# A change to a kernel

A Trainium2 kernel in raw Bass. Each change is traced through the code before it is run; then its result is given, and at the end why.

## The inputs

From the reference program:

~~~python
kernel_name = 'mk_seq_postln_d1_jaxref_r4_d14bf5'
~~~

The reference program's inputs, by name, type and shape:

~~~text
L0_attn_x: float32 [2, 4096, 256]
L0_attn_Wq: float32 [256, 256]
L0_attn_bq: float32 [256]
L0_attn_Wk: float32 [256, 256]
L0_attn_bk: float32 [256]
L0_attn_Wv: float32 [256, 256]
L0_attn_bv: float32 [256]
L0_attn_Wo: float32 [256, 256]
L0_attn_bo: float32 [256]
L0_ffn_W_r: float32 [256, 256]
L0_ffn_W_k: float32 [256, 256]
L0_ffn_W_v: float32 [256, 256]
L0_ffn_mu_r: float32 [256]
L0_ffn_mu_k: float32 [256]
~~~

## The kernel

This version passes the check below. Parts that the changes do not touch are left out, as marked.

~~~python
from contextlib import ExitStack
import concourse.bass as bass
from concourse import mybir
F32 = mybir.dt.float32
BF16 = mybir.dt.bfloat16
F16 = mybir.dt.float16
I32 = mybir.dt.int32
ALU = mybir.AluOpType
ACT = mybir.ActivationFunctionType
NB, L, D, H, DH = 2, 4096, 256, 16, 16
NT = L // 128
U = max(1, min(512, int(0.6 * 512)))
# ... lines 13 to 16 left out
KORD = [0, 1, 0, 1]
QORD = [0, 0, 1, 1]
# ... lines 19 to 157 left out
                    if n in (8, 7, 6, 4, 2, 0):
                        yield step
                        step = []
            yield step
    tail = [False]
    done = set()
    for step in project(0, (0,), True):
        plan.extend(step)
    def background():
        yield from project(0, (1,), False)
        done.add("p0")
        yield from values(0)
        yield from project(1, (0, 1), False)
        done.add("p1")
        while not {0, 1, 2} <= done:
            yield None
        yield from values(1)
        done.add("v1")
        yield from feed(0, False)
    def attention():
        for g in range(len(GROUPS)):
            while ("s", g) not in done or state["open"] or (g == G1 and "v1" not in done):
                yield None
            spare.remove("P")
            yield from attend(g, tail)
            spare.append("P")
            done.add(g)
    def selection():
        for g in range(len(GROUPS)):
            while ("c", g) not in done or "p1" not in done:
                yield None
            yield from select(g, tail)
            done.add(("s", g))
    back, att, sel = background(), attention(), selection()
    plan.append(("head", 0))
    for n in range(NB * H):
        if n + 1 < NB * H:
            while n + 1 == 8 and "p0" not in done or n + 1 >= 16 and "p1" not in done:
                plan.extend(next(back))
            plan.append(("head", n + 1))
        for p in range(NP):
            plan.append(("main", n * NP + p))
            plan.extend(next(sel, None) or [])
            step = next(att, None)
            if step is None:
                step = next(back, None)
            plan.extend(step or [])
        if n + 1 in HEAD0:
            g = HEAD0.index(n + 1) - 1
            plan.append(("cap", g))
            done.add(("c", g))
    tail[0] = True
    plan.append(("tail",))
    spare += ["D00", "D01", "D10", "D11"]
    while not set(range(len(GROUPS))) <= done:
        s = next(sel, None)
        plan.extend(s or [])
        for _ in range(1 if s else 2):
            plan.extend(next(att, None) or next(back, None) or [])
    for step in back:
        plan.extend(step)
    spare += ["C0", "C1"]
    for step in feed(1, True):
        plan.extend(step)
    return plan
def attention_rwkv(nc, x, Wq, bq, Wk, bk, Wv, bv, Wo, bo, W_r, W_k, W_v, mu_r, mu_k, out):
    ctx = ExitStack()
    with ctx:
        def sb(name, shape, dt=F32):
            return ctx.enter_context(nc.sbuf_tensor(name, shape, dt))
        def sem(name):
            return ctx.enter_context(nc.semaphore(name))
        QSC = nc.dram_tensor("QSC", [NB, 2, D, L], F16, kind="Internal").ap()
        KTC = nc.dram_tensor("KTC", [NB, 2, D, L], F16, kind="Internal").ap()
        KSC = nc.dram_tensor("KSC", [NB, 2, 2, D, L // 2], F16, kind="Internal").ap()
        QN, AO = ([nc.dram_tensor(f"{n}{b}", [L, w], F32, kind="Internal").ap() for b in range(NB)]
                  for n, w in (("QN", H * (DH + 1)), ("AO", D)))
        IDX = nc.dram_tensor("IDX", [len(GROUPS), 8, 384], I32, kind="Internal").ap()
        QNr, AOr = ([v.rearrange("n (h d) -> (n h) d", d=d) for v in vs] for vs, d in ((QN, DH + 1), (AO, DH)))
        XT = sb("XT", [128, 8192])
# ... lines 238 to 245 stand in the diff
        E = [sb(f"E{i}", [128, U]) for i in range(NE)]
        EH = [E[i][:].bitcast(BF16).rearrange("p (u w) -> p u w", w=2)[:, :, 1] for i in range(NE)]
        W2 = {n: sb("W_" + n, [128, 2, D]) for n in ("k", "o", "rT", "kT", "vT")}
        WH = {n: (sb(f"W{n}h", [128, 2, D], F16), sb(f"W{n}l", [128, 2, D], F16)) for n in ("k", "q", "v")}
        ident = sb("ident", [128, 128])
        identh = sb("identh", [128, 128], F16)
        onesb = sb("onesb", [128, 128], BF16)
        trib = sb("trib", [128, 128], BF16)
        cols = sb("cols", [128, 16])
        bvb = sb("bvb", [128, D])
        bob = sb("bob", [128, D])
        zero = sb("zero", [128, D])
        tokc = sb("tokc", [128, NT], F16)
        halfc = sb("halfc", [128, 1])
        xpart = sb("xpart", [128, 2, 8])
        xbar = sb("xbar", [128, 2])
        SCR = sb("SCR", [128, 8768])
        kf, kt = SCR[:, 0:1024], SCR[:, 5632:6656]
        sp2 = [[SCR[:, 2048 + 512 * (2 * i + s):2560 + 512 * (2 * i + s)].bitcast(F16) for s in range(2)]
               for i in range(2)]
        xin = [SCR[:, 5632 + 1024 * i:6656 + 1024 * i].rearrange("p (j c) -> p j c", j=4) for i in range(2)]
        qn = SCR[:, 7680:8768].rearrange("p (j h d) -> p j h d", j=8, d=DH + 1)
        OB = SCR[:, 0:2048].bitcast(F16).rearrange("p (a n) -> p a n", a=16)
        OA = SCR[:, 2048:4608].bitcast(F16).rearrange("p (a n) -> p a n", a=A_COLS)
        QG = SCR[:, 4608:5016].rearrange("p (k d) -> p k d", d=DH + 1)
        QST = SCR[:, 5400:6936].bitcast(F16).rearrange("p (k d) -> p k d", d=128)
        EL = [SCR[:, 6936 + 154 * i:7090 + 154 * i].bitcast(F16)[:, 0:U] for i in range(NE)]
        fa = sb("fa", [128, NT * 8], F16)
        fb = sb("fb", [128, NT * 8], F16)
        SPr = sb("SPr", [128, NT, 8, 2])
        SS = [sb(f"S{g}", [128, NT, n]) for g, (_, _, n) in enumerate(GROUPS)]
        slotf = sb("slotf", [128, NT, 8])
        msk = sb("msk", [128, NT, 8], BF16)
        msk2 = sb("msk2", [128, NT, 8], BF16)
        msk3 = sb("msk3", [128, NT, 8], BF16)
        cand = sb("cand", [128, 8], I32)
        vbit = sb("vbit", [128, 8], I32)
        need = sb("need", [128, 8])
        cntb = sb("cntb", [128, 8])
        sloti = sb("sloti", [128, NT, 8], I32)
        slb = sb("slb", [128, NT, 8], I32)
        hoff = sb("hoff", [A_COLS, 8, 16], I32)
        idw = sb("idw", [A_COLS, 8, 16], I32)
        idxs = [sb(f"idxs{i}", [128, 8, 3], I32) for i in range(len(GROUPS))]
        MH = sb("MH", [128, 24])
        QT = [sb(f"QT{i}", [128, 320], F16) for i in range(2)]
        OT = [sb(f"OT{i}", [2 * DH + 1, 384]) for i in range(2)]
        rec = sb("rec", [128, 3])
        osum = sb("osum", [128, 3, DH])
        OG = [sb(f"OG{i}", [128, 3, DH]) for i in range(2)]
        room = [0]
        def ff_tiles(count, w=D):
            tiles = [XT[:, room[0] + w * i:room[0] + w * (i + 1)] for i in range(count)]
            room[0] += w * count
            return tiles
        fx, fao, fh, fx1, fr = ff_tiles(3), ff_tiles(3), ff_tiles(2), ff_tiles(4), ff_tiles(2)
        faT, fm0, fm1, fk, fk2 = ([c.rearrange("p (k n) -> p k n", k=2) for c in ff_tiles(2)] for _ in range(5))
        fmp = [c.rearrange("p (k n) -> p k n", k=2) for c in ff_tiles(2)]
        x1T = [c.rearrange("p (k n) -> p k n", k=2) for c in ff_tiles(3, 258)]
        fo = [*ff_tiles(2), W2["k"][:, 0, :], W2["k"][:, 1, :]]
        fst = sb("fst", [128, 2, 6])
        fmv = sb("fmv", [128, 4, 2])
        frs = sb("frs", [128, 4, 2])
        CP = ctx.enter_context(nc.psum_tensor("CP", [128, 2, 512], F32))
        BP = ctx.enter_context(nc.psum_tensor("BP", [128, 512], F32))
        PV = ctx.enter_context(nc.psum_tensor("PV", [128, 512], F32))
        DP = ctx.enter_context(nc.psum_tensor("DP", [128, 2, 1024], F32))
        BANK = {"C0": CP[:, 0, :], "C1": CP[:, 1, :], "B": BP[:], "P": PV[:], "D0": DP[:, 0, :], "D1": DP[:, 1, :],
                "D00": DP[:, 0, 0:512], "D01": DP[:, 0, 512:1024], "D10": DP[:, 1, 0:512], "D11": DP[:, 1, 512:1024]}
        BQ, BK, MR, MK, SH, MR1, MK1, KB = (slice(2 * i, 2 * i + 2) for i in range(8))
        l_w, l_z, l_m, l_i, l_g, l_q = (sem(n) for n in ("l_w", "l_z", "l_m", "l_i", "l_g", "l_q"))
        l_x, l_s, l_k, l_o, l_a = ([sem(f"{n}{i}") for i in range(2)] for n in ("l_x", "l_s", "l_k", "l_o", "l_a"))
        l_f = [sem(f"l_f{i}") for i in range(3)]
        l_out = [sem(f"l_out{i}") for i in range(4)]
        consts, wsplit, zeroed, ffw_pe, ffw_act = (sem(n) for n in ("consts", "wsplit", "zeroed", "ffw_pe", "ffw_act"))
        q_act, q_dve, q_pool = sem("q_act"), sem("q_dve"), sem("q_pool")
        xt_pe, xt_act, xt_dve, kb_pe, kb_dve = (sem(n) for n in ("xt_pe", "xt_act", "xt_dve", "kb_pe", "kb_dve"))
        kp_pe, kp_act, kp_dve, kp_sum = (sem(n) for n in ("kp_pe", "kp_act", "kp_dve", "kp_sum"))
        s_hi, s_lo = sem("s_hi"), sem("s_lo")
        qp_pe, qp_act, qt_pe, qt_act, qn_z = (sem(n) for n in ("qp_pe", "qp_act", "qt_pe", "qt_act", "qn_z"))
        val_pe, val_act, val_dve = (sem(n) for n in ("val_pe", "val_act", "val_dve"))
        sc_c, sc_d, ab_full, rowmax, cap = (sem(n) for n in ("sc_c", "sc_d", "ab_full", "rowmax", "cap"))
        sel_cmp, sel_tree, sel_pe, sel_cnt, sel_m = (sem(n) for n in ("sel_cmp", "sel_tree", "sel_pe", "sel_cnt", "sel_m"))
        sel_sl, sel_f, sel_ob, sel_tk, sel_oa, sel_ix = (sem(n) for n in (
            "sel_sl", "sel_f", "sel_ob", "sel_tk", "sel_oa", "sel_ix"))
        arr, ah_pe, ah_act, s_pe, ex_act, el_g, el_d = (sem(n) for n in (
            "arr", "ah_pe", "ah_act", "s_pe", "ex_act", "el_g", "el_d"))
        pv_pe, ot_act, ot_pe, og_dve = (sem(n) for n in ("pv_pe", "ot_act", "ot_pe", "og_dve"))
        f_t0, f_at, f_xb, f_yp, f_y, f_s1, f_r1, f_x1 = (sem(n) for n in (
            "f_t0", "f_at", "f_xb", "f_yp", "f_y", "f_s1", "f_r1", "f_x1"))
        f_t1, f_x1T, f_fmp, f_mx, f_r, f_th, f_k, f_rl, f_sq = (sem(n) for n in (
            "f_t1", "f_x1T", "f_fmp", "f_mx", "f_r", "f_th", "f_k", "f_rl", "f_sq"))
        f_v, f_o1, f_o2, f_s2, f_r2, f_o3, f_z = (sem(n) for n in (
            "f_v", "f_o1", "f_o2", "f_s2", "f_r2", "f_o3", "f_z"))
        ctx.enter_context(nc.allow_non_contiguous_dma(reason="columns, indices and maxima are small"))
        plan = schedule()
        low = {}
        for token in plan:
            if token[0] == "st":
# ... lines 345 to 352 stand in the diff
            return next(g for g in range(len(GROUPS)) if HEAD0[g] <= n < HEAD0[g + 1])
        block = ctx.enter_context(nc.Block())
        @block.tensor
        def _(pe):
            owed = {}
            def claim(bank):
                banks = {"D0": ("D0", "D00", "D01"), "D1": ("D1", "D10", "D11"), "D00": ("D00", "D0"), "D01": ("D01", "D0"),
                         "D10": ("D10", "D1"), "D11": ("D11", "D1")}.get(bank, (bank,))
                for b in banks:
                    for s, v in owed.pop(b, ()):
                        pe.wait_ge(s, v)
                return BANK[bank]
            def transposes(o, n, src, idt, width=128):
                for i in range(n):
                    r = pe.transpose(o[:, width * i:width * i + 128], src(i), idt)
                return r
            def ffw():
                for i, n in enumerate(fraw):
                    src = fraw[n][0][:, 0:512].rearrange("p (k c) -> p k c", k=2)
                    o = claim("C%d" % (i % 2))
                    if i == 0:
                        pe.wait_ge(l_w, W_ALL)
                        pe.wait_ge(consts, 1)
                    r = transposes(o, 4, lambda q: src[:, q % 2, 128 * (q // 2):128 * (q // 2) + 128], ident[:])
                    r.then_inc(ffw_pe, 1)
                    owed["C%d" % (i % 2)] = ((ffw_act, i + 1),)
            def xt(b, c, k, bank):
                n = 16 * b + 2 * c + k + 1
                o = claim(bank)
                pe.wait_ge(l_x[c % 2], 64 * b + 16 * (c // 2 + 1))
                transposes(o, 4, lambda j: xin[c % 2][:, j, 128 * k:128 * k + 128], ident[:]).then_inc(xt_pe, 1)
                owed[bank] = ((xt_act, n), (xt_dve, n))
            def kbar(b, bank):
                o = claim(bank)
                pe.wait_ge(wsplit, 1)
                pe.wait_ge(kb_dve, 2 * b + 1)
                for h in range(2):
                    for k in range(2):
                        r = pe.matmul(o[:, h:h + 1], W2["k"][:, k, 128 * h:128 * h + 128], xbar[:, k:k + 1],
                                      start=k == 0, stop=k == 1)
                r.then_inc(kb_pe, 1)
                owed[bank] = ((kb_dve, 2 * b + 2),)
            def products(o, n, cs, ws, moving, part):
                xa, wi = ((XH, 0), (XL, 0), (XH, 1))[part]
                for k in range(2):
                    xv, wv = xa[:, k, cs], WH[n][wi][:, k, ws]
                    a, c = (wv, xv) if moving else (xv, wv)
                    r = pe.matmul(o, a, c, start=(part, k) == (0, 0), stop=(part, k) == (2, 1))
                return r
            def kmm(b, half, c, hi, part, bank):
                m = (2 * b + half) * 4 + c
                o = claim(bank)
                if (half, c, hi, part) == (0, 0, 1, 0):
                    pe.wait_ge(xt_dve, 16 * (b + 1))
                cc = c + 4 * hi
                r = products(o, "k", slice(512 * cc, 512 * cc + 512), slice(128 * half, 128 * half + 128), True, part)
                if part == 2:
                    r.then_inc(kp_pe, 1)
                    owed[bank] = ((kp_act, m + 1),) if hi else ((kp_dve, m + 1),)
            def qmm(b, half, c, j, part, bank):
                qm = (2 * b + half) * 4 + c
                o = claim(bank)
                pe.wait_ge(wsplit, 2)
                cc = 2 * c + j
                r = products(o, "q", slice(512 * cc, 512 * cc + 512), slice(128 * half, 128 * half + 128), True, part)
                if part == 2:
                    r.then_inc(qp_pe, 1)
                    owed[bank] = ((qp_act, 2 * qm + j + 1),)
            def qtr(b, half, c, j, bank):
                qm = (2 * b + half) * 4 + c
                o = claim(bank)
                pe.wait_ge(qp_act, 2 * qm + 2)
                transposes(o, 4, lambda q: kf[:, 128 * (4 * j + q):128 * (4 * j + q + 1)], ident[:]).then_inc(qt_pe, 1)
                owed[bank] = ((qt_act, 2 * qm + j + 1),)
            def val(b, t, bank):
                o = claim(bank)
                pe.wait_ge(xt_dve, 16 * (b + 1))
                pe.wait_ge(wsplit, 3)
                for part in range(3):
                    r = products(o[:, 0:D], "v", slice(128 * t, 128 * t + 128), slice(0, D), False, part)
                r.then_inc(val_pe, 1)
                owed[bank] = ((val_act, 32 * b + t + 1), (val_dve, 32 * b + t + 1))
            def main(p):
# ... lines 436 to 452 stand in the diff
                n = GROUPS[g][2]
                o = claim(bank)
                m1 = msk[:].rearrange("p t h -> p (t h)")[:, 0:NT * n].rearrange("p (t h) -> p t h", h=n)
                pe.wait_ge(sel_tree, 31 * g + r + 1)
                for j in range(4):
                    i = pe.matmul(o[:, 0:n], onesb[:], m1[:, j, :], start=j == 0, stop=j == 3)
                i.then_inc(sel_pe, 1)
                owed[bank] = ((sel_cnt, 31 * g + r + 1),)
            def masks(g):
                n = GROUPS[g][2]
                return [m[:].rearrange("p t h -> p (t h)")[:, 0:NT * n].rearrange("p (t h) -> p t h", h=n)
                        for m in (msk, msk2, msk3)]
            def need_(g, bank):
                n = GROUPS[g][2]
                o = claim(bank)
                pe.wait_ge(sel_m, 5 * g + 1)
                for j in range(NT):
                    i = pe.matmul(o[:, 0:n], onesb[:], masks(g)[0][:, j, :], start=j == 0, stop=j == NT - 1)
                i.then_inc(sel_pe, 1)
                owed[bank] = ((sel_m, 5 * g + 3),)
            def prefix(g, o, m):
                n = GROUPS[g][2]
                pe.matmul(o[:, 0:NT * n], trib[:], m, start=True, stop=False)
                for t in range(NT - 1):
                    i = pe.matmul(o[:, (t + 1) * n:NT * n], onesb[:],
                                  m[:, t:t + 1, :].broadcast_to([128, NT - 1 - t, n]), start=False, stop=t == NT - 2)
                return i
            def rank1(g, bank):
                o = claim(bank)
                pe.wait_ge(sel_m, 5 * g + 2)
                prefix(g, o, masks(g)[1]).then_inc(sel_pe, 1)
                owed[bank] = ((sel_m, 5 * g + 4),)
            def rank2(g, bank):
                o = claim(bank)
                pe.wait_ge(sel_m, 5 * g + 4)
                prefix(g, o, masks(g)[2]).then_inc(sel_pe, 1)
                owed[bank] = ((sel_m, 5 * g + 5),)
            def idx(g, h, bank):
                n = GROUPS[g][2]
                o = claim(bank)
                if h == 0:
                    pe.wait_ge(sel_tk, 16 * (g + 1))
                    pe.wait_ge(sel_oa, A_COLS * (g + 1))
                for j in range(NT):
                    i = pe.matmul(o[0:A_COLS, 0:16], OA[:, :, n * j + h], OB[:, :, n * j + h], start=j == 0,
                                  stop=j == NT - 1)
                i.then_inc(sel_pe, 1)
                owed[bank] = ((sel_ix, HEAD0[g] + h + 1),)
            def qt(g, hl, bank):
                hx = HEAD0[g] + hl
                o = claim(bank).bitcast(F16)
                pe.wait_ge(arr, 2 * g + (2 if hl else 1))
                for c, (a, w) in enumerate(CH[:2]):
                    pe.transpose(o[:, a:a + w], QST[0:w, 3 * hl + c, :], identh[0:w, 0:w])
                pe.transpose(o[:, 256:256 + CH[2][1] + 1], QST[0:52, 3 * hl + 2, :], identh[0:52, 0:52]).then_inc(ah_pe, 1)
                owed[bank] = ((ah_act, hx + 1),)
            def st(g, hl, kc, bank, on):
                hx = HEAD0[g] + hl
                o = claim(bank)
                if kc == 0:
                    pe.wait_ge(consts, 2)
                    pe.wait_ge(l_a[hx % 2], 64 * (hx // 2 + 1))
                    pe.wait_ge(ah_act, hx + 1)
                pe.matmul(o[:, 0:U], KA[hx % 2][0:KR, 128 * kc:128 * kc + 128], QT[hx % 2][0:KR, 0:U], start=True,
                          stop=True).then_inc(s_pe, 1)
                owed[bank] = ((ex_act, hx * NT + kc + 1),)
            def pv(g, hl, kc):
                hx = HEAD0[g] + hl
                a, h = hx * NT + kc, hx % H
                if kc == 0:
                    claim("P")
                    pe.wait_ge(val_dve, 32 * (hx // H + 1))
                on, count = low[a]
                pe.wait_ge(el_of[on], count)
                pe.matmul(PV[0:2 * DH + 1, 0:U], VS[:, kc, h, :], EH[a % NE], start=kc == 0, stop=False)
                pe.matmul(PV[0:2 * DH + 1, 0:U], VS[:, kc, h, :], EL[a % NE], start=False,
                          stop=kc == NT - 1).then_inc(pv_pe, 1)
                owed["P"] = ((ot_act, hx + 1),)
            def otr(g, hl, bank):
                hx = HEAD0[g] + hl
                o = claim(bank)
                pe.wait_ge(ot_act, hx + 1)
                for c in range(3):
                    r = pe.transpose(o[:, 64 * c:64 * c + 2 * DH + 1], OT[hx % 2][:, 128 * c:128 * c + 128],
                                     ident[0:2 * DH + 1, 0:2 * DH + 1])
                r.then_inc(ot_pe, 1)
                owed[bank] = ((og_dve, hx + 1),)
# ... lines 540 to 549 left out
            def f2(b, t, bank, late):
# ... lines 551 to 553 left out
                two(o, faT[k % 2], W2["o"]).then_inc(f_yp, 1)
# ... lines 555 to 561 left out
            def f6(b, t, bank, late):
# ... lines 563 to 567 left out
                two(o, fm0[k % 2], W2["rT"]).then_inc(f_r, 1)
                owed[bank] = ((f_th, k + 1),)
            def f6k(b, t, bank, late):
                k = NT * b + t
                o = claim(bank)
                for m in range(2):
                    for c in range(2):
                        r = pe.matmul(o[:, 128 * m:128 * m + 128], W2["kT"][:, c, 128 * m:128 * m + 128],
# ... lines 576 to 578 left out
            def f7(b, t, bank, late):
# ... lines 580 to 582 left out
                two(o, fk2[k % 2], W2["vT"]).then_inc(f_v, 1)
# ... lines 584 to 591 left out
        def _(act):
            seq = Seq(q_act)
            bank_of = {}
            def ffw():
                for i, n in enumerate(fraw):
                    act.wait_ge(ffw_pe, i + 1)
                    act.activation(W2[n][:].rearrange("p k c -> p (k c)"), BANK["C%d" % (i % 2)], ACT.Copy,
# ... lines 599 to 647 left out
            def main(p):
                for j in range(2):
                    after(act, rowmax, p - 2)
                    act.wait_ge(sc_c, 2 * p + j + 1)
# ... lines 652 to 657 left out
            def qt(g, hl, bank):
                hx = HEAD0[g] + hl
                after(act, s_pe, NT * (hx - 1))
                act.wait_ge(ah_pe, hx + 1)
                act.copy(QT[hx % 2][:, 0:U], BANK[bank].bitcast(F16)[:, 0:U]).then_inc(ah_act, 1)
# ... lines 663 to 667 left out
            def fin(g, hl):
                hx = HEAD0[g] + hl
                after(act, ot_pe, hx - 1)
                act.wait_ge(consts, 2)
                act.wait_ge(pv_pe, NT * (hx + 1))
                act.copy(OT[hx % 2][:, 0:U], PV[0:2 * DH + 1, 0:U]).then_inc(ot_act, 1)
# ... lines 674 to 678 left out
            def f4(b, t, bank, late):
# ... lines 680 to 687 left out
                if late:
                    act.wait_ge(q_act, q)
                    after(act, f_mx, k)
                    for m, cb in enumerate((MR1, MK1)):
# ... lines 692 to 715 left out
        def _(dve):
# ... lines 717 to 722 left out
            def kbar(b, bank):
                q = seq.mark(dve.reduce_sum(xbar[:], xpart[:], mybir.AxisListType.X))
                dve.wait_ge(q_dve, q)
                dve.tensor_scalar(xbar[:], xbar[:], 1.0 / L, None, ALU.mult).then_inc(kb_dve, 1)
                dve.wait_ge(wsplit, 4)
# ... lines 728 to 872 left out
            def otr(g, hl, bank):
                hx = HEAD0[g] + hl
                sv = BANK[bank][:, 0:192].rearrange("p (c d) -> p c d", c=3)
                dve.wait_ge(ot_pe, hx + 1)
                after(dve, og_dve, hx)
# ... lines 878 to 882 left out
                after(dve, l_o[hx % 2], 48 * (hx // 2))
                dve.tensor_tensor(OG[hx % 2][:], osum[:], rec[:].unsqueeze(2).broadcast_to([128, 3, DH]),
# ... lines 885 to 911 left out
            def f5(b, t, late):
                if late:
# ... lines 914 to 919 left out
                    for m, ca in enumerate((MR, MK)):
# ... lines 921 to 956 left out
        def _(pool):
# ... lines 958 to 960 left out
            def setup():
# ... lines 962 to 972 left out
                pool.iota(tokc[:], pattern=[[128, NT]], base=-L // 2, channel_multiplier=1,
# ... lines 974 to 977 left out
                pool.memset(KA[0][64:128, :], MC)
                q = seq.mark(pool.memset(KA[1][64:128, :], MC))
# ... lines 980 to 982 left out
                for n, sc in (("k", WS / 2), ("q", WS), ("v", WS)):
                    w, (wh, wl) = wraw[n], WH[n]
                    pool.wait_ge(q_pool, seq.mark(pool.tensor_scalar(w, w, sc, 0.0, ALU.mult, ALU.add)))
                    pool.wait_ge(q_pool, seq.mark(pool.tensor_copy(wh[:], w)))
                    pool.tensor_tensor(wl[:], w, wh[:], ALU.subtract).then_inc(wsplit, 1)
# ... lines 988 to 990 left out
                pool.tensor_scalar(cols[:, MK1], cols[:, MK], -1.0, 1.0, ALU.mult, ALU.add).then_inc(wsplit, 1)
# ... lines 992 to 1023 left out
            def slots(g):
# ... lines 1025 to 1030 left out
                pool.wait_ge(q_pool, seq.mark(pool.iota(hoff[:], pattern=[[1, 8], [0, 16]],
                                                        base=16 * (L // 2) + GROUPS[g][1], channel_multiplier=0)))
# ... lines 1033 to 1048 left out
            def gath(g, h):
# ... lines 1050 to 1055 left out
                for c, (_, w) in enumerate(CH):
# ... lines 1057 to 1060 left out
            def arrange(g, ha, hb):
                a = slice(3 * ha, 3 * hb)
# ... lines 1063 to 1083 left out
            def put(g, hl):
                hx = HEAD0[g] + hl
                b, h = divmod(hx, H)
                i = hx % 2
                ixf = idxs[g][:].rearrange("p h c -> p (h c)")
                bv3 = bvb[:, DH * h:DH * h + DH].unsqueeze(1).broadcast_to([128, 3, DH])
                pool.wait_ge(og_dve, hx + 1)
                pool.wait_ge(q_pool, seq.mark(pool.tensor_tensor(OG[i][:], OG[i][:], bv3, ALU.add)))
                pool.wait_ge(l_z, 32)
                for c, (_, w) in enumerate(CH):
# ... lines 1094 to 1127 left out
            def f5(b, t, late):
# ... lines 1129 to 1135 left out
                for m, (ca, cb) in enumerate(((MR, MR1), (MK, MK1))):
# ... lines 1137 to 1139 left out
                                           ALU.mult, ALU.add)
                        i = pool.tensor_scalar(fm[:, c, :], cur[:, c, :], cols[:, ca.start + c:ca.start + c + 1], 0.0,
                                               ALU.mult, ALU.add)
                    pool.wait_ge(q_pool, seq.mark(i))
                    i = pool.tensor_tensor(fm, fm, fmp[m], ALU.add)
                i.then_inc(f_mx, 1)
            def f6k(b, t, bank, late):
                if not late:
                    k = NT * b + t
                    after(pool, f_v, k - 1)
                    pool.wait_ge(f_rl, k + 1)
                    pool.tensor_tensor(fk2[k % 2], fk[k % 2], fk[k % 2], ALU.mult).then_inc(f_sq, 1)
            def f7(b, t, bank, late):
                if not late:
                    k = NT * b + t
                    pool.wait_ge(f_o1, k + 1)
                    pool.tensor_tensor(fo[k % 4], fo[k % 4], fx1[k % 4], ALU.add).then_inc(f_o2, 1)
            def f8(b, t, late):
                k = NT * b + t
                after(pool, f_o3, k - 1)
                pool.wait_ge(f_s2, k + 1)
                rstd(2 + k % 2, late).then_inc(f_r2, 1)
            def f9(b, t, late):
                if not late:
                    k = NT * b + t
                    r = frs[:, 2 + k % 2, :]
                    pool.wait_ge(f_r2, k + 1)
                    pool.tensor_scalar(fo[k % 4], fo[k % 4], r[:, 0:1], r[:, 1:2], ALU.mult, ALU.add).then_inc(f_o3, 1)
            stages = dict(qzero=qzero, ksum=ksum, split=split, cmp=cmp, slots=slots, ob=ob, qgzero=qgzero, gath=gath, arr=arrange,
                          st=st, put=put, f1=f1, f2=f2, f3=f3, f5=f5, f6k=f6k, f7=f7, f8=f8, f9=f9)
            setup()
            for stage, *args in plan:
                if stage in stages:
                    stages[stage](*args)
        @block.sync
        def _(sp):
            def setup():
                for d, w in ((wraw["k"], Wk), (wraw["q"], Wq), (wraw["v"], Wv), (W2["o"][:], Wo)):
                    sp.dma_start(d, w.rearrange("(k p) n -> p k n", p=128)).then_inc(l_w, 16)
                for buf, w in fraw.values():
                    sp.dma_start(buf[:, 0:512].rearrange("p (k c) -> p k c", k=2),
                                 w.rearrange("(k p) c -> p k c", p=128)).then_inc(l_w, 16)
                for c, v in ((BQ, bq), (BK, bk), (MR, mu_r), (MK, mu_k)):
                    for k in range(2):
                        sp.dma_start(cols[:, c.start + k:c.start + k + 1],
                                     v[128 * k:128 * k + 128].unsqueeze(1)).then_inc(l_w, 16)
                for d, v in ((bvb, bv), (bob, bo)):
                    sp.dma_start(d[:], v.partition_broadcast(128)).then_inc(l_w, 16)
                sp.wait_ge(zeroed, 1)
                for b in range(NB):
                    sp.dma_start(AO[b].rearrange("(t p) c -> p t c", p=128),
                                 zero[:].unsqueeze(1).broadcast_to([128, NT, D])).then_inc(l_z, 16)
            def xload(b, c):
                if b and c < 2:
                    sp.wait_ge(xt_pe, 16 * b)
                    sp.wait_ge(s_lo, 24 * b)
                after(sp, xt_pe, 16 * b + 2 * (c - 1) if c >= 2 else 0)
                sp.dma_start(xin[c % 2], x[b][512 * c:512 * c + 512, :].rearrange("(j p) c -> p j c", p=128)).then_inc(
                    l_x[c % 2], 16)
            def split(k, src, b, half, c, fast):
                i = k % 2
                hs = slice(128 * half, 128 * half + 128)
                for m, s in enumerate((s_hi, s_lo)):
                    if src == "q":
                        o, v = QSC[b, m, hs, 1024 * c:1024 * c + 1024], sp2[i][m]
                    elif src == "kf":
                        o = KSC[b, m, :, hs, 512 * c:512 * c + 512].rearrange("m p n -> p m n")
                        v = sp2[i][m].rearrange("p (m n) -> p m n", m=2)
                    else:
                        o = KTC[b, m, hs, :].rearrange("p (m n) -> p m n", m=2)[:, :, 512 * c:512 * c + 512]
                        v = sp2[i][m].rearrange("p (m n) -> p m n", m=2)
                    sp.wait_ge(s, k + 1)
                    sp.dma_start(o, v).then_inc(l_s[i], 16)
            def qstore(b, half, c):
                qm = (2 * b + half) * 4 + c
                sp.wait_ge(qt_act, 2 * qm + 2)
                sp.dma_start(QN[b][1024 * c:1024 * c + 1024, 136 * half:136 * half + 136].rearrange("(j p) c -> p j c", p=128),
                             qn.rearrange("p j h d -> p j (h d)")).then_inc(l_q, 16)
            def head(n):
                b, h = divmod(n, H)
                i = n % 2
                hr = slice(16 * h, 16 * h + 16)
                after(sp, sc_d, NP * (n - 1))
# ... lines 1223 to 1236 stand in the diff
                sp.wait_ge(cap, g + 1)
                for h in range(n):
                    c0 = (h0 + h) * (DH + 1) + DH
                    sp.dma_start(QN[b][:, c0:c0 + 1].rearrange("(t p) o -> p t o", p=128), SS[g][:, :, h:h + 1]).then_inc(
                        l_m, 16)
            def ixdma(g):
                n = GROUPS[g][2]
                sp.wait_ge(sel_ix, HEAD0[g + 1])
                sp.dma_start(IDX[g, 0:n, 0:16 * A_COLS].rearrange("h (a b) -> a h b", b=16), idw[:, 0:n, :]).then_inc(l_i, 16)
                sp.wait_ge(l_i, 64 * g + 16)
                for c, (a0, w) in enumerate(CH):
                    sp.dma_start(idxs[g][0:w, 0:n, c], IDX[g, 0:n, a0:a0 + w].rearrange("h s -> s h")).then_inc(l_i, 16)
            def ka(g, hl):
                hx = HEAD0[g] + hl
# ... lines 1251 to 1256 stand in the diff
                k = NT * b + t
                i = k % 3
                if t == 0:
                    for s in l_o:
                        sp.wait_ge(s, 48 * (H // 2) * (b + 1))
                    sp.wait_ge(val_pe, NT * NB)
                    after(sp, f_o3, NT * b)
                after(sp, f_y, k - 2)
                after(sp, f_t0, k - 2)
                sp.dma_start(fx[i], x[b][128 * t:128 * t + 128, :]).then_inc(l_f[i], 16)
                sp.dma_start(fao[i], AO[b][128 * t:128 * t + 128, :]).then_inc(l_f[i], 16)
            def f9(b, t, late):
                k = NT * b + t
                sp.wait_ge(f_o3, k + 1)
                sp.dma_start(out[b, 128 * t:128 * t + 128, :], fo[k % 4]).then_inc(l_out[k % 4], 16)
            stages = dict(xload=xload, split=split, qstore=qstore, head=head, sel=sel, ixdma=ixdma, ka=ka, f0=f0, f9=f9)
            setup()
            for stage, *args in plan:
                if stage in stages:
                    stages[stage](*args)
            for s in l_out:
                sp.wait_ge(s, 16 * NB * NT // 4)
_INS = ['L0_attn_x', 'L0_attn_Wq', 'L0_attn_bq', 'L0_attn_Wk', 'L0_attn_bk', 'L0_attn_Wv', 'L0_attn_bv',
        'L0_attn_Wo', 'L0_attn_bo', 'L0_ffn_W_r', 'L0_ffn_W_k', 'L0_ffn_W_v', 'L0_ffn_mu_r', 'L0_ffn_mu_k']
def kernel(**inputs):
    import numpy as np
    import concourse.bacc as bacc
    from concourse.bass_utils import run_bass_kernel_spmd as run
    nc = bacc.Bacc("TRN2", target_bir_lowering=False, num_devices=1)
    arrays, args = {}, []
    for name in _INS:
        a = np.ascontiguousarray(inputs[name])
        arrays[f"in_{name}"] = a
        args.append(nc.dram_tensor(f"in_{name}", a.shape, F32, kind="ExternalInput").ap())
    out = nc.dram_tensor("out_0", (NB, L, D), F32, kind="ExternalOutput").ap()
    attention_rwkv(nc, *args, out)
    r = run(nc, [arrays], core_ids=[0])
    return r.results[0]["out_0"]
~~~

## The check

Each version is built for the chip and then run in the instruction-level simulator with its race detector on. The run must end, and the outputs must be finite and agree with the reference within bounds. A version can fail by a data race, a semaphore race, a deadlock, NaN or inf, wrong values, a read of memory that it has not written, or a refusal by the build. The simulator fills memory that was never written with NaN and refuses most reads of bytes that still belong to an earlier tile.

## Change 1, to the kernel above

~~~diff
--- before.py
+++ after.py
@@ -238,8 +238,9 @@
         XH = XT[:, 0:4096].bitcast(F16).rearrange("p (k n) -> p k n", k=2)
         XL = XT[:, 4096:8192].bitcast(F16).rearrange("p (k n) -> p k n", k=2)
         VS = sb("VS", [128, NT, H, 2 * DH + 1], F16)
-        KS = [sb(f"KS{i}", [128, 2, L // 4], F16) for i in range(2)]
-        QS = [sb(f"QS{i}", [128, L], F16) for i in range(2)]
+        KSQ = sb("KSQ", [128, 2, L // 2], F16)
+        QSQ = sb("QSQ", [128, L], F16)
+        KS, QS = ([v[64 * i:64 * i + 64] for i in range(2)] for v in (KSQ, QSQ))
         KA = [sb(f"KA{i}", [128, L], F16) for i in range(2)]
         AB = [sb(f"AB{i}", [128, 1024]) for i in range(3)]
         JK = [sb(f"JK{i}", [128, 1024], BF16) for i in range(2)]
@@ -345,8 +346,8 @@
                 a = (HEAD0[token[1]] + token[2]) * NT + token[3]
                 low[a] = (token[5], 1 + sum(on == token[5] for on, _ in low.values()))
         el_of = {"G": el_g, "D": el_d}
-        wraw = {"k": W2["k"][:], "q": QS[1][:, 0:1024].bitcast(F32).rearrange("p (k n) -> p k n", k=2),
-                "v": QS[1][:, 1024:2048].bitcast(F32).rearrange("p (k n) -> p k n", k=2)}
+        wraw = {"k": W2["k"][:], "q": KA[1][:, 0:1024].bitcast(F32).rearrange("p (k n) -> p k n", k=2),
+                "v": KA[1][:, 1024:2048].bitcast(F32).rearrange("p (k n) -> p k n", k=2)}
         fraw = {"rT": (AB[0], W_r), "kT": (AB[1], W_k), "vT": (AB[2], W_v)}
         W_ALL = 16 * (4 + 3 + 8 + 2)
         def group_of(n):
@@ -436,17 +437,16 @@
                 n, t, u = p // NP, p // 2 % NT, p % 2
                 i = n % 2
                 if p % NP == 0:
-                    pe.wait_ge(l_k[i], 256 * (n // 2 + 1))
-                rows = [slice(0, 64), slice(64, 128)]
-                qs = [QS[i][z, 128 * t:128 * t + 128] for z in rows]
-                for j, z in enumerate(rows):
+                    pe.wait_ge(l_k[i], 128 * (n // 2 + 1))
+                qs = QS[i][:, 128 * t:128 * t + 128]
+                ks = [KS[i][:, :, 1024 * u + 512 * j:1024 * u + 512 * j + 512] for j in range(2)]
+                for j in range(2):
                     o = claim("C%d" % j)
-                    pe.matmul(o, qs[j], KS[i][z, 1, 512 * u:512 * u + 512], start=True, stop=True).then_inc(sc_c, 1)
+                    pe.matmul(o, qs, ks[j][:, 1, :], start=True, stop=True).then_inc(sc_c, 1)
                     owed["C%d" % j] = ((ab_full, 2 * p + j + 1),)
                 o = claim("D%d" % u)
-                for j, z in enumerate(rows):
-                    r = pe.matmul(o[:, 512 * j:512 * j + 512], qs[j], KS[i][z, 0, 512 * u:512 * u + 512], start=True,
-                                  stop=True)
+                for j in range(2):
+                    r = pe.matmul(o[:, 512 * j:512 * j + 512], qs, ks[j][:, 0, :], start=True, stop=True)
                 r.then_inc(sc_d, 1)
                 owed["D%d" % u] = ((rowmax, p + 1),)
             def cnt(g, r, bank, copy):
@@ -1223,14 +1223,11 @@
                 if h % 8 == 0:
                     for s in l_s:
                         sp.wait_ge(s, 192 * (2 * b + h // 8 + 1))
-                if n == 1:
-                    sp.wait_ge(wsplit, 3)
-                for z in range(2):
-                    for r, m in enumerate(KORD):
-                        sp.dma_start(KS[i][64 * z + 16 * r:64 * z + 16 * r + 16, :, :],
-                                     KSC[b, m, :, hr, 1024 * z:1024 * z + 1024].rearrange("m p n -> p m n")).then_inc(l_k[i], 16)
-                    for r, m in enumerate(QORD):
-                        sp.dma_start(QS[i][64 * z + 16 * r:64 * z + 16 * r + 16, :], QSC[b, m, hr, :]).then_inc(l_k[i], 16)
+                for r, m in enumerate(KORD):
+                    sp.dma_start(KS[i][16 * r:16 * r + 16, :, :],
+                                 KSC[b, m, :, hr, :].rearrange("m p n -> p m n")).then_inc(l_k[i], 16)
+                for r, m in enumerate(QORD):
+                    sp.dma_start(QS[i][16 * r:16 * r + 16, :], QSC[b, m, hr, :]).then_inc(l_k[i], 16)
             def sel(g):
                 b, h0, n = GROUPS[g]
                 sp.wait_ge(l_q, 128 * (b + 1))
@@ -1251,6 +1248,8 @@
                 b, h = divmod(hx, H)
                 hr = slice(16 * h, 16 * h + 16)
                 after(sp, s_pe, NT * (hx - 1))
+                if hx == 1:
+                    sp.wait_ge(wsplit, 3)
                 for r, m in enumerate(KORD):
                     sp.dma_start(KA[hx % 2][16 * r:16 * r + 16, :], KTC[b, m, hr, :]).then_inc(l_a[hx % 2], 16)
             def f0(b, t, late):
~~~

### Trace

1. The diff, hunk by hunk.
- Hunk 1: four tensors `KS0/1` [128, 2, 1024] and `QS0/1` [128, 4096] become `KSQ` [128, 2, 2048] and `QSQ` [128, 4096], F16; slot i is partitions 64i to 64i+63.
- Hunk 2: `wraw["q"]` and `wraw["v"]` move from `QS[1]` to `KA[1][:, 0:1024]` and `KA[1][:, 1024:2048]`.
- Hunk 3: PE `main` waits `l_k[i] >= 128 * (n // 2 + 1)`; both j matmuls take the same 64 partitions; key columns become `1024 * u + 512 * j`; banks C0, C1, D0, D1.
- Hunk 4: SP `head` issues 8 DMAs instead of 16 and loses `sp.wait_ge(wsplit, 3)` at `n == 1`.
- Hunk 5: SP `ka` gains `sp.wait_ge(wsplit, 3)` at `hx == 1`.

2. Space and shapes. `KSQ` is 8192 bytes per partition, as `KS0` plus `KS1` were; `QSQ` is 8192 against 16384 before. SBUF use falls by 8 KiB. The K load writes [16, 2, 2048] from `KSC[b, m, :, hr, :]` rearranged to [16, 2, 2048]; the Q load is [16, 4096] on both sides. For i = 1 the operands start at partition 64, which the old `slice(64, 128)` also used. Each matmul writes 512 fp32 columns, one bank. Nothing printed is an illegal operand.

3. The `l_k` count. Each head makes 4 + 4 DMAs of 16, so 128. Head 0: `l_k[0]` reaches 128, wait 128. Head 1: `l_k[1]` 128, wait 128. Head 14: eighth use of slot 0, 1024, wait `128 * 8`. Head 31: `128 * 16 = 2048`. Can head n+2's increments fill head n's count? `after(sp, sc_d, NP * (n - 1))` holds head n's loads until head n-2's matmuls are complete, so one head per semaphore is in flight. The same line covers the overwrite of slot i, and head n+1 writes the other 64 partitions while head n is read.

4. Key columns. With p = 0..63 per head, t = p // 2 % 32, u = p % 2. Before, block j held KSC columns `1024 * j` onward, so (u, j) read column `1024j + 512u`: u = 0 read 0 and 1024, u = 1 read 512 and 1536. Now u = 0 reads 0 and 512, u = 1 reads 1024 and 1536; the last slice ends at 2048, in bounds. For each t all four blocks are still read, and C bank j and D half j still use the same block for m = 1 and m = 0. The row maxima are combined over u in lines that are left out; the printed lines show only a regrouping of the same blocks.

5. PSUM and row tiles. Before, j = 0 and j = 1 were different row tiles and wrote different banks (C0, C1; D halves of 512 columns each). Now all four matmuls of one p share a row tile. At a head boundary the row tile changes from 0 to 64, and does it then write a bank the other tile is writing? `claim("C%d" % j)` waits `ab_full >= 2 * p + j + 1` of the previous p, and `claim("D%d" % u)` waits `rowmax`, both raised by readers after the earlier write. The claims close it.

6. The removed wait. `wsplit >= 3` at head 1 kept the loads into `QS[1]` behind the pool's reads of the raw weights parked there. No raw weight lives in `QSQ` now, and `wraw["k"]` stays in `W2["k"]`. Its removal exposes nothing in the printed lines.

7. The new wait. `ka` with hx = 1 is the first to write `KA[1][16 * r:16 * r + 16, :]`, partitions 0 to 63. The pool's last read of `wraw["v"]` is `pool.tensor_tensor(wl[:], w, wh[:], ALU.subtract).then_inc(wsplit, 1)` on the third trip (k gives 1, q gives 2, v gives 3). The wait orders those DMAs after the reads, and `wsplit` comes from `setup`, so no cycle forms.

8. Other writers of `KA[1]`. The raw weights are [128, 2, 256] F32 views, so they cover all 128 partitions: `wraw["q"]` bytes 0 to 2047, `wraw["v"]` bytes 2048 to 4095 of each row. Pool `setup` holds `q = seq.mark(pool.memset(KA[1][64:128, :], MC))`, which writes partitions 64 to 127, bytes 0 to 8191. SP `setup` begins with `sp.dma_start(d, w.rearrange("(k p) n -> p k n", p=128)).then_inc(l_w, 16)` for `wraw["q"]` and `wraw["v"]`, with no wait ahead of them: the first SP wait, `sp.wait_ge(zeroed, 1)`, follows these DMAs. Two writers now share partitions 64 to 127, bytes 0 to 4095 of `KA[1]`.

9. Is the pair ordered? The DMA side waits on nothing, so the memset cannot be ordered before the loads. The only possible order is a pool wait ahead of the memset that covers `l_w`, directly or through another engine. The pool lines 962 to 972, 974 to 977 and 980 to 982 are left out, so the place of that wait is not visible. No printed line orders the two writes. The Trainium skill, page Trainium Architecture — The Big Picture, states that engines synchronize only through semaphores and that unsynchronized access to the same memory is a hazard. On the printed lines this is a write-write race at the start of the run.

10. The values, under either order. If the memset lands first, the DMAs put Wq and Wv over the constant, and the pool then scales them in place with `pool.tensor_scalar(w, w, sc, 0.0, ALU.mult, ALU.add)`. Rows 64 to 127 of `KA[1]`, F16 columns 0 to 2047, then hold fp32 bit patterns, and `ka` rewrites only rows 0 to 63. `st` reads `KA[hx % 2][0:KR, 128 * kc:128 * kc + 128]`; `KR` is left out, but any row above 63 for odd hx and kc = 0..15 is then junk that can decode as F16 NaN or inf. If the memset lands last, the split loop, which follows it in pool `setup`, reads the `MC` pattern as weights for half the partitions, and Q and V come out wrong. The diff neither moves the memset nor narrows it, so `MC` and the weights cannot both survive.

11. Weighing. Steps 2 to 7 close on printed lines, with the regrouping in step 4 resting partly on omitted code. The overlap of step 8 is certain on every schedule, and the version cannot give the right result. It is met in `setup`, before any matmul. With no printed order between `pool.memset(KA[1][64:128, :], MC)` and the weight loads, the race detector should report the pair first; NaN or wrong values from step 10 would come later, and would come first only if an omitted pool wait that covers `l_w` stands ahead of the memset. The forecast is a data race on `KA[1]`.

Verdict before the run: it fails with a data race (chance of passing: 3 in 100).

### Result

The version failed with a data race.

~~~text
RaceCondition: Single-core race (core 0)
WRITE(KA1) without proper synchronization with prior op WRITE(KA1) that updates l_w to 32, but this WRITE only waited on l_w >= 0. The prior op is SDMA packets on HWDGE queue of SP (qSPDynamicHW) engines 0,1,2,3,4,5,6,7,8,9,10,11,12,13,14,15 (#1 on engine 0).
Prior Instruction I-62987 :  SP DMACopy out=[dt.float32@KA1_set:[[2048, 128], [256, 2], [1, 256]]] in=[dt.float32@in_L0_attn_Wq_set:[[256, 128], [32768, 2], [1, 256]]] queue=qSPDynamicHW mode=Copy oob_is_err=True cce_op=AluOpType.bypass single_packet=False ant_dge_precooked=True  update:S[l_w]+=16
Current Instruction I-56376 :  PL Memset out=[dt.float16@KA1_set+262144:[[4096, 64], [1, 4096]]] mode=Const constant=24576  update:S[q_pool]++1
~~~

## Trying a fix

Steps 8 and 9 found it: I-62987 is the `Wq` load into `KA1`, I-56376 the `MC` memset, which waited on `l_w >= 0`. The raw weights need bytes no memset shares; `QSQ` has them, if head 0, its first overwriter, waits for `wsplit` 3.

~~~diff
--- before.py
+++ after.py
@@ -347,6 +347,6 @@
                 low[a] = (token[5], 1 + sum(on == token[5] for on, _ in low.values()))
         el_of = {"G": el_g, "D": el_d}
-        wraw = {"k": W2["k"][:], "q": KA[1][:, 0:1024].bitcast(F32).rearrange("p (k n) -> p k n", k=2),
-                "v": KA[1][:, 1024:2048].bitcast(F32).rearrange("p (k n) -> p k n", k=2)}
+        wraw = {"k": W2["k"][:], "q": QSQ[:, 0:1024].bitcast(F32).rearrange("p (k n) -> p k n", k=2),
+                "v": QSQ[:, 1024:2048].bitcast(F32).rearrange("p (k n) -> p k n", k=2)}
         fraw = {"rT": (AB[0], W_r), "kT": (AB[1], W_k), "vT": (AB[2], W_v)}
         W_ALL = 16 * (4 + 3 + 8 + 2)
@@ -1224,4 +1224,6 @@
                     for s in l_s:
                         sp.wait_ge(s, 192 * (2 * b + h // 8 + 1))
+                if n == 0:
+                    sp.wait_ge(wsplit, 3)
                 for r, m in enumerate(KORD):
                     sp.dma_start(KS[i][16 * r:16 * r + 16, :, :],
@@ -1249,6 +1251,4 @@
                 hr = slice(16 * h, 16 * h + 16)
                 after(sp, s_pe, NT * (hx - 1))
-                if hx == 1:
-                    sp.wait_ge(wsplit, 3)
                 for r, m in enumerate(KORD):
                     sp.dma_start(KA[hx % 2][16 * r:16 * r + 16, :], KTC[b, m, hr, :]).then_inc(l_a[hx % 2], 16)
~~~

The weights leave `KA[1]`, so its memset meets no load. Pool reads them before `wsplit` reaches 3, and SP issues head 0 and head 1 loads only after that, covering both halves of `QSQ`. No space is added. The wait depends on pool `setup`, which comes before the planned stages, so a deadlock is unlikely. The remaining risk is a fault in the regrouped columns or a left-out line that touches these tensors. Chance of passing: 88 in 100.

The patched version passed the check.

The run confirms that `QSQ` can hold both raw weights with the wait at `n == 0`; the patched version was not run on a chip. It cures the fault, since memset and loads no longer share bytes. It gives up no freedom of head 0: its loads already stood behind the third increment of `wsplit`. All four increments already stood ahead of head 0, because its loads wait on `l_s` for stored K halves, which are formed after `kbar`, where DVE waits for `wsplit` 4. The 64-row slots and eight loads per head stay.

## Why change 1 failed

Two writes to the same bytes by different queues need a semaphore between them. The rule comes from the message, and the Trainium skill, page Trainium Architecture — The Big Picture, agrees: engines synchronize only through semaphores. In the original kernel the memset was safe because the weights sat in `QS[1]`. A chip would be harmed too, since a memset landing last replaces half of the weight partitions with `MC` (not run).

The trace in hindsight. Step 8 decided it by finding the memset and the weight loads on the same bytes of `KA[1]`. Step 9 rested on left-out pool lines; the message settles that doubt, since the memset waited only on `l_w >= 0`. Step 10 rested on the unprinted `KR`: the loss of `MC` matters only if `st` reads rows above 63 (not run). The patched version lacks that second fault, as `KA[1]` holds no weights there. Steps 4 and 5 leaned on left-out code for the row maxima and the increments of `ab_full` and `rowmax`; the patched version keeps those changed lines, which clears them in the simulator only.

To carry over. When staging data is moved into a buffer borrowed from a later stage, list every writer of that buffer, setup memsets included, and compare partitions and bytes. Bytes that hold a constant written once at setup are free for staging only if that write is ordered after the last read of the staged data, and a wait before the buffer's later loads does not order that write.
